# Rescheduling of the edge-sort batches beside the gather rounds, with the third sort's read-out and decode moved into the dense phase

A Trainium2 kernel in raw Bass, reviewed for correctness before it was run.

## The reference

~~~python
import numpy as np
import jax
import jax.numpy as jnp
def _softmax(x, axis=-1):
    return jax.nn.softmax(x, axis=axis)
def _gelu(x):
    return jax.nn.gelu(x, approximate=True)
def _silu(x):
    return jax.nn.silu(x)
def _sigmoid(x):
    return jax.nn.sigmoid(x)
def _layernorm(x, axis=-1, eps=1e-05):
    m = jnp.mean(x, axis=axis, keepdims=True)
    v = jnp.var(x, axis=axis, keepdims=True)
    return (x - m) / jnp.sqrt(v + eps)
def _scatter_add(tgt, idx, src, axis=0):
    return tgt.at[idx].add(src)
def _segment_sum(src, seg, n):
    return jax.ops.segment_sum(src, seg, n)
kernel_name = 'mk_gnn_preln_d2_gnn_r32_651906'
def setup_inputs(seed: int=0):
    np.random.seed(seed)
    _w = jnp.asarray
    def _rec_inputs():
        import jax
        import jax.numpy as jnp
        _gk = jax.random.key(seed)
        x = -0.0003713 + 1 * jax.random.normal(jax.random.fold_in(_gk, 1), (3125, 128), jnp.float32)
        src = jax.random.randint(jax.random.fold_in(_gk, 2), (50000,), 0, 3125, jnp.int32)
        dst = jax.random.randint(jax.random.fold_in(_gk, 3), (50000,), 0, 3125, jnp.int32)
        _o = jnp.argsort(dst, stable=True)
        src = src[_o]
        dst = dst[_o]
        edge_type_16 = jax.random.randint(jax.random.fold_in(_gk, 13), (50000,), 0, 16, jnp.int32)
        return (x, src, dst, edge_type_16)
    x, src, dst, edge_type_16 = _rec_inputs()
    def _L0_gnn_setup():
        import jax, jax.numpy as jnp
        import numpy as np
        N_NODES = 3125
        N_EDGES = 50000
        D = 128
        key = jax.random.key(seed)
        ks = jax.random.split(key, 6)
        feat = jax.random.normal(ks[0], (N_NODES, D), dtype=jnp.float32)
        src = jax.random.randint(ks[1], (N_EDGES,), 0, N_NODES, dtype=jnp.int32)
        dst = jax.random.randint(ks[2], (N_EDGES,), 0, N_NODES, dtype=jnp.int32)
        eps = jnp.zeros((1,), dtype=jnp.float32)
        scale = 1.0 / np.sqrt(D)
        W1 = jax.random.normal(ks[3], (D, D), dtype=jnp.float32) * scale
        b1 = jnp.zeros((D,), dtype=jnp.float32)
        W2 = jax.random.normal(ks[4], (D, D), dtype=jnp.float32) * scale
        b2 = jnp.zeros((D,), dtype=jnp.float32)
        return {'feat': feat, 'src': src, 'dst': dst, 'eps': eps, 'W1': W1, 'b1': b1, 'W2': W2, 'b2': b2}
    _L0_gnn_all = _L0_gnn_setup()
    _L0_gnn_in = {k: v for k, v in _L0_gnn_all.items() if k in ('eps', 'W1', 'b1', 'W2', 'b2')}
    del _L0_gnn_all
    def _L1_gnn_setup():
        import jax, jax.numpy as jnp
        import numpy as np
        N_NODES = 3125
        N_EDGES = 18750
        D_IN = 128
        D_OUT = 128
        N_REL = 16
        N_BASES = 8
        key = jax.random.key(seed)
        ks = jax.random.split(key, 6)
        x = jax.random.normal(ks[0], (N_NODES, D_IN), dtype=jnp.float32)
        edge_index = jax.random.randint(ks[1], (2, N_EDGES), 0, N_NODES, dtype=jnp.int64)
        edge_type = jax.random.randint(ks[2], (N_EDGES,), 0, N_REL, dtype=jnp.int64)
        b_lim = float(np.sqrt(6.0 / (D_IN + D_OUT)))
        c_lim = float(np.sqrt(6.0 / (N_REL + N_BASES)))
        w_lim = float(np.sqrt(6.0 / (D_IN + D_OUT)))
        bases = jax.random.uniform(ks[3], (N_BASES, D_IN, D_OUT), jnp.float32, -b_lim, b_lim)
        coefficients = jax.random.uniform(ks[4], (N_REL, N_BASES), jnp.float32, -c_lim, c_lim)
        w_self = jax.random.uniform(ks[5], (D_OUT, D_IN), jnp.float32, -w_lim, w_lim)
        return {'x': x, 'edge_index': edge_index, 'edge_type': edge_type, 'bases': bases, 'coefficients': coefficients, 'w_self': w_self}
    _L1_gnn_all = _L1_gnn_setup()
    _L1_gnn_in = {k: v for k, v in _L1_gnn_all.items() if k in ('bases', 'coefficients', 'w_self')}
    del _L1_gnn_all
    return {'x': x, 'src': src, 'dst': dst, 'edge_type_16': edge_type_16, 'L0_gnn_eps': _L0_gnn_in['eps'], 'L0_gnn_W1': _L0_gnn_in['W1'], 'L0_gnn_b1': _L0_gnn_in['b1'], 'L0_gnn_W2': _L0_gnn_in['W2'], 'L0_gnn_b2': _L0_gnn_in['b2'], 'L1_gnn_bases': _L1_gnn_in['bases'], 'L1_gnn_coefficients': _L1_gnn_in['coefficients'], 'L1_gnn_w_self': _L1_gnn_in['w_self']}
def reference(x, src, dst, edge_type_16, L0_gnn_eps, L0_gnn_W1, L0_gnn_b1, L0_gnn_W2, L0_gnn_b2, L1_gnn_bases, L1_gnn_coefficients, L1_gnn_w_self):
    import jax
    import jax.numpy as jnp
    def _L0_gnn_ref(feat, src, dst, eps, W1, b1, W2, b2):
        import jax, jax.numpy as jnp
        import numpy as np
        N_NODES = 3125
        N_EDGES = 50000
        D = 128
        msgs = feat[src]
        neigh = jax.ops.segment_sum(msgs, dst, num_segments=N_NODES)
        rst = (1.0 + eps[0]) * feat + neigh
        h = jax.nn.relu(rst @ W1 + b1)
        h = h @ W2 + b2
        return jax.nn.relu(h)
    def _L1_gnn_ref(x, edge_index, edge_type, bases, coefficients, w_self):
        import jax, jax.numpy as jnp
        import numpy as np
        N_NODES = 3125
        N_EDGES = 18750
        D_IN = 128
        D_OUT = 128
        N_REL = 16
        N_BASES = 8
        out = x @ w_self.T
        weights = jnp.einsum('rb,bio->rio', coefficients, bases)
        row, col = (edge_index[0], edge_index[1])
        xc = x[col]
        n_rel = weights.shape[0]
        msg = jnp.zeros((xc.shape[0], w_self.shape[0]), dtype=x.dtype)
        for r in range(n_rel):
            sel = (edge_type == r)[:, None]
            msg = msg + jnp.where(sel, xc @ weights[r], jnp.zeros((), x.dtype))
        out = out.at[row].add(msg)
        return out
    edge_index = jnp.stack([src, dst])
    h = jnp.maximum(_layernorm(x, axis=-1), 0.0)
    x = x + _L0_gnn_ref(h, src, dst, L0_gnn_eps, L0_gnn_W1, L0_gnn_b1, L0_gnn_W2, L0_gnn_b2)
    h = jnp.maximum(_layernorm(x, axis=-1), 0.0)
    x = x + _L1_gnn_ref(h, edge_index, edge_type_16, L1_gnn_bases, L1_gnn_coefficients, L1_gnn_w_self)
    return x
_drawn_inputs = setup_inputs
def setup_inputs(seed=0):
    import zlib
    import numpy as np
    out = dict(_drawn_inputs(seed))
    spreads = {'L0_gnn_b1': (0.0, 0.595), 'L0_gnn_b2': (0.0, 0.413)}
    factors = {}
    for name, (base, spread) in spreads.items():
        noise = np.random.default_rng([zlib.crc32(name.encode()), seed]).standard_normal(out[name].shape)
        drawn = base * np.exp(spread * noise) if base else spread * noise
        out[name] = jnp.asarray(drawn.astype(out[name].dtype))
    for name, factor in factors.items():
        out[name] = (out[name] * factor).astype(out[name].dtype)
    return out
~~~

## The kernel before

This version passed the check below.

Parts that the change does not touch are left out, as marked.

~~~python
import numpy as np
import concourse.bass as bass
from concourse import mybir
from contextlib import ExitStack
F32 = mybir.dt.float32
F16 = mybir.dt.float16
BF16 = mybir.dt.bfloat16
I32 = mybir.dt.int32
ALU = mybir.AluOpType
ACT = mybir.ActivationFunctionType
AX = mybir.AxisListType
N_NODES, N_EDGES, D, N_REL, N_BASES = 3125, 50000, 128, 16, 8
P = 128
TILES = 25
NP = N_NODES // TILES
DIV_MUL, DIV_SHIFT = 5243, 17
BUCKETS = -(-TILES // 2)
WIDE = 2 * NP
EC = 400
EP = N_EDGES // EC
SORTS = [(0, 0, 144, 8, 5), (0, 144, 256, 11, 4), (1, 0, 400, 4, 6)]
COLS = [cols for _, _, cols, _, _ in SORTS]
GROUP = [group for *_, group, _ in SORTS]
GROUPS = [groups for *_, groups in SORTS]
RING = [a * b for a, b in zip(GROUP, GROUPS)]
MOST = [(EP * cols + BUCKETS * (P - 1)) // P for cols in COLS]
ROUNDS = [-(-most // ring) for most, ring in zip(MOST, RING)]
CHUNKS = [rounds * ring for rounds, ring in zip(ROUNDS, RING)]
CHUNKS_BEFORE = [sum(CHUNKS[:s]) for s in range(3)]
COLS_BEFORE = [sum(COLS[:s]) for s in range(3)]
WIDEST = max(CHUNKS)
HOTS = [10, 11, 12]
assert all(ring % hots == 0 for ring, hots in zip(RING, HOTS))
GROW = [-(-group // 4) * 4 for group in GROUP]
BATCH = 8
BATCH_BUFS = 2
BESIDE_ROUNDS = [0, 3, 6]
PER_ROUND = [0] + [COLS[s] // (BATCH * BESIDE_ROUNDS[s]) // BATCH_BUFS * BATCH_BUFS for s in (1, 2)]
AHEAD = [COLS[s] // BATCH - BESIDE_ROUNDS[s] * PER_ROUND[s] for s in range(3)]
BATCHES_BEFORE = [c // BATCH for c in COLS_BEFORE]
assert all(n % BATCH_BUFS == 0 for n in PER_ROUND) and all(c % BATCH == 0 for c in COLS)
BIG = 1000.0
BANK = 512
BT = BANK // D
NBANK = -(-TILES // BT)
SPLIT = 112
EPS = 1e-5
BASES_FIRST = 6
Z_LAG = 6
def build(nc, x, src, dst, etype, eps, W1, b1, W2, b2, bases, coef, w_self, out):
    ctx = ExitStack()
    with ctx:
        def sb(name, shape, dt):
            return ctx.enter_context(nc.sbuf_tensor(name, shape, dt))
        def sem(name):
            return ctx.enter_context(nc.semaphore(name))
        h_table = nc.dram_tensor("h_table", [N_NODES, D], F32).ap()
        z_table = nc.dram_tensor("z_table", [N_NODES * N_REL, D], F32).ap()
        iota_i = sb("iota_i", [P, BANK], I32)
        pidx_i = sb("pidx_i", [P, 4], I32)
        iota_f = sb("iota_f", [P, BANK], F32)
        iota_h = sb("iota_h", [P, BANK], F16)
        iota_run = sb("iota_run", [P, P, BATCH], F16)
        pidx = sb("pidx", [P, 4], F32)
        ident = sb("ident", [P, P], F32)
        before = sb("before", [P, P], F32)
        ones = sb("ones", [P, P], F32)
        zeros_h = sb("zeros_h", [P, P], F16)
        w1_sb = sb("w1_sb", [D, D], F32)
        w2_sb = sb("w2_sb", [D, D], F32)
        ws_sb = sb("ws_sb", [D, D], F32)
        wsT = sb("wsT", [D, D], F32)
# ... lines 73 to 103 left out
        tile_of = sb("tile_of", [P, 4], F32)
        tile_off = [sb(f"tile_off{s}", [1, ROUNDS[s] * GROUPS[s], GROW[s]], I32) for s in range(3)]
        chunk_hot = sb("chunk_hot", [EP, BATCH_BUFS, BATCH, WIDEST], F16)
        place_hot = sb("place_hot", [EP, BATCH_BUFS, P, BATCH], F16)
        place_val_a = sb("place_val_a", [EP, BATCH_BUFS, P, BATCH], F16)
        place_val_b = sb("place_val_b", [EP, BATCH_BUFS, BATCH, P], F16)
        row_of = [sb(f"row_of{s}", [P, CHUNKS[s]], I32) for s in range(3)]
        key_of = [sb(f"key_of{s}", [P, CHUNKS[s]], F32) for s in range(3)]
        row_stage = sb("row_stage", [P, max(GROUPS), max(GROUP)], I32)
        gathered = sb("gathered", [P, max(RING), D], F32)
        node_hot = sb("node_hot", [P, max(HOTS), WIDE], F32)
# ... lines 115 to 131 left out
        ps = ctx.enter_context(nc.psum_tensor("ps", [P, 8, BANK], F32))
        psf = ps[:, :, :].rearrange("p b c -> p (b c)")
        LASTB = NBANK - 1
        USED = (TILES - BT * LASTB) * D
# ... lines 136 to 139 left out
        for w in CHUNKS:
            parts = [(0, 0, w, ps[:, 7, 0:w]), (1, 0, min(w, room), ps[:, LASTB, USED:USED + min(w, room)])]
            if w > room:
                parts.append((1, room, w, ps[:, 7, w:w + w - room]))
# ... lines 144 to 157 left out
        batch_used = sem("batch_used")
        sorted_read = sem("sorted_read")
        decoded = sem("decoded")
        staged = [[sem(f"staged{l}_{g}") for g in range(GROUPS[l])] for l in range(3)]
        begun = sem("begun")
        got = [[sem(f"got{l}_{g}") for g in range(GROUPS[l])] for l in range(3)]
        nhot_ready = sem("nhot_ready")
        nhot_used = sem("nhot_used")
# ... lines 166 to 168 left out
        centred = sem("centred")
        norm_ready = sem("norm_ready")
        h_ready = sem("h_ready")
        h_stored = sem("h_stored")
        rst_ready = sem("rst_ready")
        featT_ps = sem("featT_ps")
        featT_ready = sem("featT_ready")
        hid_ps = sem("hid_ps")
        hid_ready = sem("hid_ready")
        y_ps = sem("y_ps")
        y_used = sem("y_used")
        h2T_ps = sem("h2T_ps")
        h2T_ready = sem("h2T_ready")
        wsT_ps = sem("wsT_ps")
        wsT_ready = sem("wsT_ready")
        wrel_ready = sem("wrel_ready")
        z_ps = sem("z_ps")
        z_even, z_odd = sem("z_even"), sem("z_odd")
        z_stored = [sem(f"z_stored{s}") for s in range(4)]
        self_ps = sem("self_ps")
        self_used = sem("self_used")
        out_ready = sem("out_ready")
        out_stored = sem("out_stored")
        x_rows = x.rearrange("(p t) d -> p t d", t=TILES)
        h_rows = h_table.rearrange("(p t) d -> p t d", t=TILES)
        z_rows = z_table.rearrange("(p t r) d -> p t (r d)", t=TILES, r=N_REL)
        out_rows = out.rearrange("(p t) d -> p t d", t=TILES)
        PARTS = ((0, SPLIT), (SPLIT, NP))
        groups = [(BT * g, min(TILES, BT * (g + 1))) for g in range(NBANK)]
        def z_half(n):
            return psf[0:NP, (4 + 2 * (n % 2)) * BANK:(6 + 2 * (n % 2)) * BANK]
        def batches_ahead(engine, s, sort_batch, taken=0):
            buf = BATCHES_BEFORE[s] + taken
            turns = (AHEAD[s] - taken) // BATCH_BUFS
            if turns:
                with engine.Fori(0, turns) as r:
                    for b in range(BATCH_BUFS):
                        sort_batch(s, r * BATCH_BUFS + (taken + b), (buf + b) % BATCH_BUFS)
            for b in range(taken + turns * BATCH_BUFS, AHEAD[s]):
                sort_batch(s, b, (BATCHES_BEFORE[s] + b) % BATCH_BUFS)
        def rounds_beside(engine, s, group_work, sort_batch):
            if BESIDE_ROUNDS[s + 1]:
                with engine.Fori(0, BESIDE_ROUNDS[s + 1]) as r:
                    for g in range(GROUPS[s]):
                        group_work(s, g, r)
                        for b in range(g * PER_ROUND[s + 1] // GROUPS[s], (g + 1) * PER_ROUND[s + 1] // GROUPS[s]):
                            sort_batch(s + 1, r * PER_ROUND[s + 1] + (AHEAD[s + 1] + b),
                                       (BATCHES_BEFORE[s + 1] + AHEAD[s + 1] + b) % BATCH_BUFS)
        def rounds_rest(engine, s, group_work):
            beside = (BESIDE_ROUNDS + [0])[s + 1]
            if beside < ROUNDS[s]:
                with engine.Fori(beside, ROUNDS[s]) as r:
                    for g in range(GROUPS[s]):
                        group_work(s, g, r)
        block = ctx.enter_context(nc.Block())
        def stage_rows(sp, s):
            sp.wait_ge(decoded, s + 1)
            if s:
                for g in range(GROUPS[s]):
                    sp.wait_ge(nhot_used, CHUNKS_BEFORE[s] - RING[s - 1] + min((g + 1) * GROUP[s], RING[s - 1]) + RING[0])
                    sp.dma_start(row_stage[:, g, 0:GROUP[s]],
                                 row_of[s][:, g * GROUP[s]:(g + 1) * GROUP[s]]).then_inc(staged[s][g], 16)
            with nc.sync.Fori(min(s, 1), ROUNDS[s]) as r:
                for g in range(GROUPS[s]):
                    sp.wait_ge(nhot_used, r * RING[s] + (CHUNKS_BEFORE[s] + (g + 1) * GROUP[s] + RING[0] - RING[s]))
                    sp.dma_start(row_stage[:, g, 0:GROUP[s]],
                                 row_of[s][:, bass.ds(r * RING[s] + g * GROUP[s], GROUP[s])]).then_inc(staged[s][g], 16)
        @block.sync
        def _(sp):
            for t, d in ((dst_i, dst), (src_i, src)):
                sp.dma_start(t[:, :], d.rearrange("(p c) -> p c", c=EC)).then_inc(ld_edge, 16)
            for p0, p1 in PARTS:
                sp.dma_start(x_sb[p0:p1, :, :], x_rows[p0:p1, :, :]).then_inc(ld_x, 16)
            sp.dma_start(coef_sb[:, :], coef.rearrange("(o r) b -> o (r b)", o=1).to_broadcast([P, N_REL * N_BASES])).then_inc(ld_c, 16)
            sp.dma_start(bases_sb[:, :, :], bases.rearrange("b i o -> i b o")).then_inc(ld_c, 16)
            sp.dma_start(type_i[:, :], etype.rearrange("(p c) -> p c", c=EC)).then_inc(ld_type, 16)
            sp.dma_start(w1_sb[:, :], W1).then_inc(ld_w, 16)
            sp.dma_start(w2_sb[:, :], W2).then_inc(ld_w, 16)
            sp.dma_start(ws_sb[:, :], w_self).then_inc(ld_w, 16)
# ... lines 248 to 255 left out
            for t in range(TILES):
                for half in range(2):
                    slot = (2 * t + half) % 4
                    if half == 0:
                        sp.wait_ge(z_even, t + 1)
                    else:
                        sp.wait_ge(z_odd, t + 1)
                    for p0, p1 in PARTS:
# ... lines 264 to 273 left out
        def _(pool):
            pool.iota(iota_i[:, :], [[1, BANK]], base=0, channel_multiplier=0).then_inc(iota_done, 1)
            pool.iota(pidx_i[:, :], [[P, 4]], base=0, channel_multiplier=1).then_inc(iota_done, 1)
            def add_bases(b0, b1):
                for b in range(b0, b1):
                    base = bases_sb[:, b:b + 1, :].to_broadcast([D, N_REL, D])
                    share = coef_sb[:, :].rearrange("p (r b) -> p r b", b=N_BASES)[:, :, b:b + 1].to_broadcast([D, N_REL, D])
                    pool.tensor_tensor((w_part if b else w_rel)[:, :, :], base, share, ALU.mult).then_inc(wrel_ready, 1)
                    if b:
                        pool.wait_ge(wrel_ready, 2 * b)
# ... lines 284 to 296 left out
            for s in range(3):
                table = h_table if s < 2 else z_table
                if s == 2:
                    pool.wait_ge(nhot_used, RING[0] + CHUNKS_BEFORE[2])
                    add_bases(BASES_FIRST, N_BASES)
                    for q in range(3):
                        pool.wait_ge(z_stored[q], 32 * ((2 * TILES - q + 3) // 4))
                with nc.gpsimd.Fori(0, ROUNDS[s]) as r:
                    for g in range(GROUPS[s]):
                        if s < 2:
                            pool.wait_ge(h_stored, 32)
                        else:
                            pool.wait_ge(z_stored[3], 32 * ((2 * TILES - 3 + 3) // 4))
                        pool.wait_ge(staged[s][g], r * 16 + 16)
                        pool.sem_inc(begun, 1)
                        for i in range(GROUP[s]):
                            pool.indirect_dma_start(
                                gathered[:, g * GROUP[s] + i, :], None, table,
                                bass.IndirectOffsetOnAxis(ap=row_stage[:, g, i:i + 1], axis=0)).then_inc(got[s][g], 16)
        @block.scalar
        def _(act):
            done = 0
            def own(ins):
                nonlocal done
                ins.then_inc(a, 1)
                done += 1
                act.wait_ge(a, done)
            act.wait_ge(consts_done, 1)
            act.wait_ge(ld_x, 32)
            for t in range(TILES):
                last = nc.scalar.activation(h_sb[:, t, :], x_sb[:, t, :], ACT.Copy, accum_out=row_sum[:, t:t + 1])
            own(last)
            own(nc.scalar.activation(neg_mean[:, :, 0], row_sum[:, :], ACT.Copy, scale=-1.0 / D))
            for t in range(TILES):
                last = nc.scalar.activation(h_sb[:, t, :], x_sb[:, t, :], ACT.Square, bias=neg_mean[:, t, :],
                                            accum_out=square_sum[:, t:t + 1])
            own(last)
            nc.scalar.activation(sd[:, :], square_sum[:, :], ACT.Sqrt, bias=epsc[0:NP, :], scale=1.0 / D).then_inc(sd_ready, 1)
            def sort_batch(s, batch, buf):
                l, c0, *_ = SORTS[s]
                act.wait_ge(place_ready, batch + (BATCHES_BEFORE[s] + 1))
                for i in range(BATCH):
                    nc.scalar.activation(place_val_b[:, buf, i, :], place_hot[:, buf, :, i], ACT.Copy,
                                         scale=code_b[l][:, bass.ds(batch * BATCH + (c0 + i), 1)]).then_inc(val_ready, 1)
            batches_ahead(nc.scalar, 0, sort_batch)
            for s in (1, 2):
                batches_ahead(nc.scalar, s, sort_batch)
                with nc.scalar.Fori(0, BESIDE_ROUNDS[s]) as r:
                    for b in range(PER_ROUND[s]):
                        sort_batch(s, r * PER_ROUND[s] + (AHEAD[s] + b), (BATCHES_BEFORE[s] + AHEAD[s] + b) % BATCH_BUFS)
            for step in range(NBANK + Z_LAG):
                g = step - 1
                if 0 <= g < NBANK:
                    act.wait_ge(hid_ps, g + 1)
                    w = (groups[g][1] - groups[g][0]) * NP
                    nc.scalar.activation(hidT[:, 0:w], ps[:, 2, 0:w], ACT.Relu, bias=b1_sb[:, :]).then_inc(hid_ready, 1)
                g = step
                if 0 <= g < NBANK:
                    act.wait_ge(featT_ps, g + 1)
                    w = (groups[g][1] - groups[g][0]) * NP
                    nc.scalar.copy(featT[:, 0:w], ps[:, g % 2, 0:w]).then_inc(featT_ready, 1)
                g = step - 3
                if 0 <= g < NBANK:
                    a0, a1 = groups[g]
                    act.wait_ge(var_ready, g + 1)
                    nc.scalar.activation(sd[:, a0:a1], mv[:, a0:a1, 1], ACT.Sqrt, bias=epsc[0:NP, :]).then_inc(sd_ready, 1)
                g = step - 4
                if 0 <= g < NBANK:
                    a0, a1 = groups[g]
                    act.wait_ge(norm_ready, g + 1)
                    nc.scalar.activation(h_sb[:, a0:a1, :], h_sb[:, a0:a1, :], ACT.Relu).then_inc(h_ready, 1)
                g = step - 5
                if 0 <= g < NBANK:
                    a0, a1 = groups[g]
                    act.wait_ge(h2T_ps, g + 1)
                    nc.scalar.copy(h2T[:, a0 * NP:a1 * NP], ps[:, g % 2, 0:(a1 - a0) * NP]).then_inc(h2T_ready, 1)
                g = step - Z_LAG
                if 0 <= g < NBANK:
                    for t in range(*groups[g]):
                        n = 2 * t + 1
                        act.wait_ge(z_ps, n + 1)
                        if n >= 4:
                            act.wait_ge(z_stored[n % 4], 32 * (n // 4))
                        nc.scalar.copy(z_stage[:, n % 4, :], z_half(n)).then_inc(z_odd, 1)
        @block.vector
        def _(dve):
            done = 0
# ... lines 384 to 388 left out
            V = nc.vector
# ... lines 390 to 398 left out
            V.tensor_copy(iota_run[:, :, :],
                          iota_i[:, 0:P].rearrange("p (v o) -> p v o", o=1).to_broadcast([P, P, BATCH]))
            own(V.tensor_copy(pidx[:, :], pidx_i[:, :]))
            V.tensor_scalar(ident[:, :], iota_f[:, 0:P], pidx[:, 0:1], None, ALU.is_equal)
# ... lines 403 to 418 left out
            def rank_views(s):
                l, c0, cols, *_ = SORTS[s]
                cs = slice(c0, c0 + cols)
                row = (src_i if l == 0 else row_i)[:, cs]
                member_f = member_flat[:, 0:BUCKETS * cols]
                running_f = spare[0:EP, 0:BUCKETS * cols]
                return l, cs, row, low_i[:, cs], t0[:, cs], t1[:, cs], member_f, running_f
            def rank_count(s):
                l, cs, row, low, scr0, scr1, member_f, running_f = rank_views(s)
                cols = COLS[s]
                key = ends_i[l][:, cs]
                member = member_f.rearrange("p (b c) -> p b c", c=cols)
# ... lines 431 to 455 left out
                for q in range(4):
                    own(V.tensor_scalar(le_scr[:, :], upto[:, :], pidx[:, q:q + 1], 0.0, ALU.is_le, ALU.add,
                                        accum_out=tile_of[:, q:q + 1]))
                V.tensor_scalar(tile_of[:, :], tile_of[:, :], float(BUCKETS - 1), float(2 * D), ALU.min, ALU.mult).then_inc(tileof_ready, 1)
                own(V.tensor_tensor(need_f[:, :], upto[:, :], need_f[:, :], ALU.subtract))
                own(V.scalar_tensor_tensor(adjust[:, :], need_f[0:EP, :], float(P), lower[:, :], ALU.mult, ALU.add))
# ... lines 462 to 466 left out
            def rank_place(s):
                l, cs, row, low, scr0, scr1, member_f, running_f = rank_views(s)
                spot = pos_i[:, cs]
                member = member_f.rearrange("p (b c) -> p b c", c=COLS[s])
                running = running_f.rearrange("p (b c) -> p b c", c=COLS[s])
                for b in range(BUCKETS):
                    last = V.scalar_tensor_tensor(running[:, b, :], running[:, b, :], adjust[:, b:b + 1], member[:, b, :],
# ... lines 474 to 488 left out
                own(V.scalar_tensor_tensor(code_b[l][:, cs], scr0, -2048.0, scr1, ALU.add, ALU.add))
            def sort_batch(s, batch, buf):
                l, c0, *_ = SORTS[s]
                dve.wait_ge(batch_used, batch + (BATCHES_BEFORE[s] + 1))
                run = bass.ds(batch * BATCH + c0, BATCH)
                V.tensor_tensor(place_hot[:, buf, :, :], iota_run[0:EP, :, :],
                                place_h[l][:, run].rearrange("p (o c) -> p o c", o=1).to_broadcast([EP, P, BATCH]),
                                ALU.is_equal).then_inc(place_ready, 1)
                for i in range(BATCH):
                    V.tensor_scalar(chunk_hot[:, buf, i, 0:CHUNKS[s]], iota_h[0:EP, 0:CHUNKS[s]],
                                    chunk_f[l][:, bass.ds(batch * BATCH + (c0 + i), 1)], None, ALU.is_equal)
                dve.wait_ge(place_ready, batch + (BATCHES_BEFORE[s] + 1))
                V.tensor_tensor(place_val_a[:, buf, :, :], place_hot[:, buf, :, :],
                                code_a[l][:, run].rearrange("p (o c) -> p o c", o=1).to_broadcast([EP, P, BATCH]),
                                ALU.mult).then_inc(batch_ready, 1)
            def read_sorted(s):
                dve.wait_ge(batch_used, BATCH_BUFS + BATCHES_BEFORE[s] + COLS[s] // BATCH)
                if s:
                    dve.wait_ge(nhot_used, RING[0] + CHUNKS_BEFORE[s - 1] + BESIDE_ROUNDS[s] * RING[s - 1])
                w = CHUNKS[s]
                pa = ps[:, 7, 0:w]
# ... lines 510 to 512 left out
                for k, c0, c1, where in sort_regions[s]:
                    if k == 1:
                        last = V.tensor_scalar(s1[:, c0:c1], where, 2048.0, None, ALU.add)
                last.then_inc(sorted_read, 1)
                dve.wait_ge(sorted_read, s + 1)
                if s < 2:
                    V.memset(ps[:, LASTB, USED:BANK], 0.0)
            def decode(s):
                w = CHUNKS[s]
                own(V.tensor_tensor(s0[:, 0:w], s0[:, 0:w], s2[:, 0:w], ALU.add))
                own(V.tensor_scalar(s0[:, 0:w], s0[:, 0:w], 0.0, None, ALU.max))
                own(V.tensor_scalar(s2[:, 0:w], s0[:, 0:w], 4, 8, ALU.logical_shift_right, ALU.logical_shift_left))
                own(V.tensor_scalar(row_of[s][:, :], s1[:, 0:w], 4, None, ALU.logical_shift_right))
                V.tensor_tensor(row_of[s][:, :], row_of[s][:, :], s2[:, 0:w], ALU.add).then_inc(decoded, 1)
                dve.wait_ge(decoded, s + 1)
                own(V.tensor_scalar(s0[:, 0:w], s0[:, 0:w], 15, 4, ALU.bitwise_and, ALU.logical_shift_left))
                own(V.tensor_scalar(s1[:, 0:w], s1[:, 0:w], 15, None, ALU.bitwise_and))
                own(V.tensor_tensor(pad_f[:, 0:w], pad_f[:, 0:w], s0[:, 0:w], ALU.add))
                own(V.tensor_tensor(key_of[s][:, :], pad_f[:, 0:w], s1[:, 0:w], ALU.add))
            def node_hots(s, g, r):
                for i in range(GROUP[s]):
                    k = g * GROUP[s] + i
                    dve.wait_ge(nhot_used, r * RING[s] + (CHUNKS_BEFORE[s] + k + 1 + RING[0] - HOTS[s]))
                    V.tensor_scalar(node_hot[:, k % HOTS[s], :], iota_f[:, 0:WIDE], key_of[s][:, bass.ds(r * RING[s] + k, 1)],
                                    None, ALU.is_equal).then_inc(nhot_ready, 1)
            rank_count(0)
            rank_place(0)
            for b in range(BATCH_BUFS):
                sort_batch(0, b, b)
            dve.wait_ge(sd_ready, 1)
            V.reciprocal(rstd0[:, :, 0], sd[:, :]).then_inc(rstd0_ready, 1)
            batches_ahead(nc.vector, 0, sort_batch, BATCH_BUFS)
            read_sorted(0)
            decode(0)
            rank_count(1)
            for s in (1, 2):
                rank_place(s)
                batches_ahead(nc.vector, s, sort_batch)
                if s > 1:
                    dve.wait_ge(nhot_used, RING[0] + CHUNKS_BEFORE[s - 1])
                rounds_beside(nc.vector, s - 1, node_hots, sort_batch)
                read_sorted(s)
                decode(s)
                rounds_rest(nc.vector, s - 1, node_hots)
                if s < 2:
                    rank_count(s + 1)
            dve.wait_ge(ld_w, 96)
            own(V.tensor_scalar(eps1[:, :], eps1[:, :], 1.0, None, ALU.add))
            dve.wait_ge(nhot_used, RING[0] + CHUNKS_BEFORE[2])
            for g, (a0, a1) in enumerate(groups):
                V.scalar_tensor_tensor(h_sb[:, a0:a1, :], h_sb[:, a0:a1, :], eps1[0:NP, :],
                                       psf[0:NP, a0 * D:a1 * D].rearrange("p (t d) -> p t d", d=D),
                                       ALU.mult, ALU.add).then_inc(rst_ready, 1)
            for step in range(NBANK + Z_LAG):
                g = step - 2
                if 0 <= g < NBANK:
                    a0, a1 = groups[g]
                    y = y_sum[:, 0:a1 - a0, :]
                    dve.wait_ge(y_ps, g + 1)
                    V.tensor_tensor(y, ps[0:NP, 3, 0:(a1 - a0) * D].rearrange("p (t d) -> p t d", d=D),
                                    b2_sb[:, :, :].to_broadcast([NP, a1 - a0, D]), ALU.add).then_inc(y_used, 1)
                    dve.wait_ge(y_used, g + 1)
                    own(V.scalar_tensor_tensor(x_sb[:, a0:a1, :], y, 0.0, x_sb[:, a0:a1, :], ALU.max, ALU.add))
                    mean_var(a0, a1)
                g = step - 3
                if 0 <= g < NBANK:
                    norm(g + 1, *groups[g])
                g = step - Z_LAG
                if 0 <= g < NBANK:
                    for t in range(*groups[g]):
                        n = 2 * t
                        dve.wait_ge(z_ps, n + 1)
                        if n >= 4:
                            dve.wait_ge(z_stored[n % 4], 32 * (n // 4))
                        V.tensor_copy(z_stage[:, n % 4, :], z_half(n)).then_inc(z_even, 1)
            dve.wait_ge(wsT_ps, 1)
            V.tensor_copy(wsT[:, :], ps[:, 7, 0:D]).then_inc(wsT_ready, 1)
            for g, (a0, a1) in enumerate(groups):
                dve.wait_ge(self_ps, g + 1)
                V.tensor_tensor(x_sb[:, a0:a1, :], x_sb[:, a0:a1, :],
                                ps[0:NP, g, 0:(a1 - a0) * D].rearrange("p (t d) -> p t d", d=D), ALU.add).then_inc(self_used, 1)
            dve.wait_ge(self_used, NBANK)
            rounds_rest(nc.vector, 2, node_hots)
            dve.wait_ge(nhot_used, RING[0] + sum(CHUNKS))
            for g, (a0, a1) in enumerate(groups):
                V.tensor_tensor(x_sb[:, a0:a1, :], x_sb[:, a0:a1, :],
                                psf[0:NP, a0 * D:a1 * D].rearrange("p (t d) -> p t d", d=D), ALU.add).then_inc(out_ready, 1)
        @block.tensor
        def _(pe):
            T = nc.tensor
            pe.sem_inc(nhot_used, RING[0])
            pe.sem_inc(batch_used, BATCH_BUFS)
            pe.wait_ge(consts_done, 1)
            def zero_bank(b):
                return T.matmul(ps[:, b, :], zeros_h[:, :], iota_h[:, :], start=True, stop=False, skip_group_check=True)
            def rank_sums(l):
# ... lines 609 to 612 left out
                for q in range(-(-CHUNKS[l] // P)):
                    w = min(P, CHUNKS[l] - q * P)
                    last = T.matmul(ps[0:1, 7, q * P:q * P + w], tile_of[:, q:q + 1], ident[:, 0:w], start=True, stop=True)
                last.then_inc(tilerow_done, 1)
                pe.wait_ge(toff_ready, l + 1)
            def sort_batch(s, batch, buf):
                pe.wait_ge(batch_ready, batch + (BATCHES_BEFORE[s] + 1))
                for i in range(BATCH):
                    n = batch * BATCH + (COLS_BEFORE[s] + i + 1)
                    for k, c0, c1, where in sort_regions[s]:
                        if k:
                            pe.wait_ge(val_ready, n)
                        val = place_val_b[:, buf, i, :] if k else place_val_a[:, buf, :, i]
                        last = T.matmul(where, val, chunk_hot[:, buf, i, c0:c1], start=False, stop=False,
                                        skip_group_check=True)
                last.then_inc(batch_used, 1)
            def add_up(s, g, r):
                _, offs = nc.values_load_multi_w_load_instructions(
                    tile_off[s][0:1, bass.ds(r * GROUPS[s] + g, 1), 0:GROUP[s]].rearrange("p g i -> p (g i)"),
                    engines=[mybir.EngineType.PE], min_val=0, max_val=(BUCKETS - 1) * 2 * D,
                    skip_runtime_bounds_check_because="the row is cut to the last bucket")
                pe.wait_ge(got[s][g], r * (16 * GROUP[s]) + 16 * GROUP[s])
                for i in range(GROUP[s]):
                    k = g * GROUP[s] + i
                    pe.wait_ge(nhot_ready, r * RING[s] + (CHUNKS_BEFORE[s] + k + 1))
                    for half in range(2):
                        last = T.matmul(psf[0:NP, bass.ds(offs[i] + half * D, D)],
                                        node_hot[:, k % HOTS[s], half * NP:(half + 1) * NP], gathered[:, k, :],
                                        start=False, stop=False, skip_group_check=True)
                    last.then_inc(nhot_used, 1)
            rank_sums(0)
            for b in range(8):
                zero_bank(b)
            batches_ahead(nc.tensor, 0, sort_batch)
            pe.wait_ge(decoded, 1)
            rank_sums(1)
            zero_bank(7)
            for s in (1, 2):
                batches_ahead(nc.tensor, s, sort_batch)
                rounds_beside(nc.tensor, s - 1, add_up, sort_batch)
                pe.wait_ge(decoded, s + 1)
                rounds_rest(nc.tensor, s - 1, add_up)
                if s < 2:
                    rank_sums(s + 1)
                    zero_bank(7)
            pe.wait_ge(wrel_ready, 2 * N_BASES - 1)
            for step in range(NBANK + Z_LAG):
                g = step
                if 0 <= g < NBANK:
                    a0, a1 = groups[g]
                    pe.wait_ge(rst_ready, g + 1)
                    if g >= Z_LAG:
                        pe.wait_ge(h2T_ready, g - 5)
                    for t in range(a0, a1):
                        last = T.transpose(ps[:, g % 2, (t - a0) * NP:(t - a0 + 1) * NP], h_sb[:, t, :], ident[0:NP, 0:NP])
                    last.then_inc(featT_ps, 1)
                g = step - 2
                if 0 <= g < NBANK:
                    a0, a1 = groups[g]
                    pe.wait_ge(hid_ready, g + 1)
                    pe.wait_ge(rst_ready, min(NBANK, g + 4))
                    if g:
                        pe.wait_ge(y_used, g)
                    for t in range(a0, a1):
                        c = (t - a0) * D
                        last = T.matmul(ps[0:NP, 3, c:c + D], hidT[:, (t - a0) * NP:(t - a0 + 1) * NP], w2_sb[:, :],
                                        start=True, stop=True)
                    last.then_inc(y_ps, 1)
                g = step - 1
                if 0 <= g < NBANK:
                    w = (groups[g][1] - groups[g][0]) * NP
                    pe.wait_ge(rst_ready, min(NBANK, g + 3))
                    pe.wait_ge(ld_w, 96)
                    pe.wait_ge(featT_ready, g + 1)
                    if g:
                        pe.wait_ge(hid_ready, g)
                    T.matmul(ps[:, 2, 0:w], w1_sb[:, :], featT[:, 0:w], start=True, stop=True).then_inc(hid_ps, 1)
                g = step - 5
                if 0 <= g < NBANK:
                    a0, a1 = groups[g]
                    pe.wait_ge(h_ready, g + 2)
                    pe.wait_ge(featT_ready, min(NBANK, step))
                    if g >= 2:
                        pe.wait_ge(h2T_ready, g - 1)
                    for t in range(a0, a1):
                        last = T.transpose(ps[:, g % 2, (t - a0) * NP:(t - a0 + 1) * NP], h_sb[:, t, :], ident[0:NP, 0:NP])
                    last.then_inc(h2T_ps, 1)
                g = step - Z_LAG
                if 0 <= g < NBANK:
                    pe.wait_ge(h2T_ready, g + 1)
                    for t in range(*groups[g]):
                        for half in range(2):
                            if t:
                                pe.wait_ge(z_odd if half else z_even, t)
                            for q in range(2):
                                last = T.matmul(z_half(half)[:, q * BANK:(q + 1) * BANK], h2T[:, t * NP:(t + 1) * NP],
                                                w_rel[:, half * 8 + q * 4:half * 8 + q * 4 + 4, :], start=True, stop=True)
                            last.then_inc(z_ps, 1)
            pe.wait_ge(z_even, TILES)
            pe.wait_ge(z_odd, TILES)
            pe.wait_ge(ld_w, 96)
            T.transpose(ps[:, 7, 0:D], ws_sb[:, :], ident[:, :]).then_inc(wsT_ps, 1)
            pe.wait_ge(wsT_ready, 1)
            for g, (a0, a1) in enumerate(groups):
                for t in range(a0, a1):
                    last = T.matmul(ps[0:NP, g, (t - a0) * D:(t - a0 + 1) * D], h2T[:, t * NP:(t + 1) * NP], wsT[:, :],
                                    start=True, stop=True)
                last.then_inc(self_ps, 1)
            pe.wait_ge(self_used, NBANK)
            for b in range(NBANK):
                zero_bank(b)
            rounds_rest(nc.tensor, 2, add_up)
_INS = ["x", "src", "dst", "edge_type_16", "L0_gnn_eps", "L0_gnn_W1", "L0_gnn_b1", "L0_gnn_W2", "L0_gnn_b2",
        "L1_gnn_bases", "L1_gnn_coefficients", "L1_gnn_w_self"]
def kernel(**inputs):
    import concourse.bacc as _bacc
    from concourse.bass_utils import run_bass_kernel_spmd as _run
    nc = _bacc.Bacc("TRN2", target_bir_lowering=False, num_devices=1)
    arrays, args = {}, []
    for name in _INS:
        a = np.ascontiguousarray(inputs[name])
        arrays[f"in_{name}"] = a
        args.append(nc.dram_tensor(f"in_{name}", a.shape, mybir.dt.from_np(a.dtype), kind="ExternalInput").ap())
    out = nc.dram_tensor("out", (N_NODES, D), F32, kind="ExternalOutput").ap()
# ... lines 737 to 740 left out
~~~

## The change

The change reschedules the sort batches of the next edge block beside the rounds of the current one. The batches that no round covers now run between two runs of rounds, at a point set by `BETWEEN`, and the last group of each round carries no batch. The scalar engine's batches become one plain loop per sort. The third sort's read-out and decode move behind the layer-0 accumulation, so that the first MLP matmuls need not wait for them; the tensor engine waits on `sorted_read` before z overwrites banks 4 to 7.

~~~diff
--- before.py
+++ after.py
@@ -34,12 +34,13 @@
 GROW = [-(-group // 4) * 4 for group in GROUP]
 BATCH = 8
 BATCH_BUFS = 2
 BESIDE_ROUNDS = [0, 3, 6]
+BETWEEN = [0, 0, 3]
 PER_ROUND = [0] + [COLS[s] // (BATCH * BESIDE_ROUNDS[s]) // BATCH_BUFS * BATCH_BUFS for s in (1, 2)]
-AHEAD = [COLS[s] // BATCH - BESIDE_ROUNDS[s] * PER_ROUND[s] for s in range(3)]
+ALONE = [COLS[s] // BATCH - BESIDE_ROUNDS[s] * PER_ROUND[s] for s in range(3)]
 BATCHES_BEFORE = [c // BATCH for c in COLS_BEFORE]
-assert all(n % BATCH_BUFS == 0 for n in PER_ROUND) and all(c % BATCH == 0 for c in COLS)
+assert all(n % BATCH_BUFS == 0 for n in PER_ROUND + ALONE[1:]) and all(c % BATCH == 0 for c in COLS)
 BIG = 1000.0
 BANK = 512
 BT = BANK // D
 NBANK = -(-TILES // BT)
@@ -196,25 +197,33 @@
         PARTS = ((0, SPLIT), (SPLIT, NP))
         groups = [(BT * g, min(TILES, BT * (g + 1))) for g in range(NBANK)]
         def z_half(n):
             return psf[0:NP, (4 + 2 * (n % 2)) * BANK:(6 + 2 * (n % 2)) * BANK]
-        def batches_ahead(engine, s, sort_batch, taken=0):
-            buf = BATCHES_BEFORE[s] + taken
-            turns = (AHEAD[s] - taken) // BATCH_BUFS
+        def batches_alone(engine, s, sort_batch, taken=0):
+            first = BETWEEN[s] * PER_ROUND[s] + taken
+            last = BETWEEN[s] * PER_ROUND[s] + ALONE[s]
+            turns = (last - first) // BATCH_BUFS
             if turns:
                 with engine.Fori(0, turns) as r:
                     for b in range(BATCH_BUFS):
-                        sort_batch(s, r * BATCH_BUFS + (taken + b), (buf + b) % BATCH_BUFS)
-            for b in range(taken + turns * BATCH_BUFS, AHEAD[s]):
+                        sort_batch(s, r * BATCH_BUFS + (first + b), (BATCHES_BEFORE[s] + first + b) % BATCH_BUFS)
+            for b in range(first + turns * BATCH_BUFS, last):
                 sort_batch(s, b, (BATCHES_BEFORE[s] + b) % BATCH_BUFS)
         def rounds_beside(engine, s, group_work, sort_batch):
-            if BESIDE_ROUNDS[s + 1]:
-                with engine.Fori(0, BESIDE_ROUNDS[s + 1]) as r:
+            between = BETWEEN[s + 1]
+            for r0, r1 in ((0, between), (between, BESIDE_ROUNDS[s + 1])):
+                if r0 == between:
+                    batches_alone(engine, s + 1, sort_batch)
+                if r0 == r1:
+                    continue
+                taken = ALONE[s + 1] if r0 == between else 0
+                with engine.Fori(r0, r1) as r:
                     for g in range(GROUPS[s]):
                         group_work(s, g, r)
-                        for b in range(g * PER_ROUND[s + 1] // GROUPS[s], (g + 1) * PER_ROUND[s + 1] // GROUPS[s]):
-                            sort_batch(s + 1, r * PER_ROUND[s + 1] + (AHEAD[s + 1] + b),
-                                       (BATCHES_BEFORE[s + 1] + AHEAD[s + 1] + b) % BATCH_BUFS)
+                        share = [min(k, GROUPS[s] - 1) * PER_ROUND[s + 1] // (GROUPS[s] - 1) for k in (g, g + 1)]
+                        for b in range(*share):
+                            sort_batch(s + 1, r * PER_ROUND[s + 1] + (taken + b),
+                                       (BATCHES_BEFORE[s + 1] + taken + b) % BATCH_BUFS)
         def rounds_rest(engine, s, group_work):
             beside = (BESIDE_ROUNDS + [0])[s + 1]
             if beside < ROUNDS[s]:
                 with engine.Fori(beside, ROUNDS[s]) as r:
@@ -337,14 +346,13 @@
                 act.wait_ge(place_ready, batch + (BATCHES_BEFORE[s] + 1))
                 for i in range(BATCH):
                     nc.scalar.activation(place_val_b[:, buf, i, :], place_hot[:, buf, :, i], ACT.Copy,
                                          scale=code_b[l][:, bass.ds(batch * BATCH + (c0 + i), 1)]).then_inc(val_ready, 1)
-            batches_ahead(nc.scalar, 0, sort_batch)
+            batches_alone(nc.scalar, 0, sort_batch)
             for s in (1, 2):
-                batches_ahead(nc.scalar, s, sort_batch)
-                with nc.scalar.Fori(0, BESIDE_ROUNDS[s]) as r:
-                    for b in range(PER_ROUND[s]):
-                        sort_batch(s, r * PER_ROUND[s] + (AHEAD[s] + b), (BATCHES_BEFORE[s] + AHEAD[s] + b) % BATCH_BUFS)
+                with nc.scalar.Fori(0, COLS[s] // BATCH // BATCH_BUFS) as r:
+                    for b in range(BATCH_BUFS):
+                        sort_batch(s, r * BATCH_BUFS + b, (BATCHES_BEFORE[s] + b) % BATCH_BUFS)
             for step in range(NBANK + Z_LAG):
                 g = step - 1
                 if 0 <= g < NBANK:
                     act.wait_ge(hid_ps, g + 1)
@@ -540,31 +548,33 @@
             for b in range(BATCH_BUFS):
                 sort_batch(0, b, b)
             dve.wait_ge(sd_ready, 1)
             V.reciprocal(rstd0[:, :, 0], sd[:, :]).then_inc(rstd0_ready, 1)
-            batches_ahead(nc.vector, 0, sort_batch, BATCH_BUFS)
+            batches_alone(nc.vector, 0, sort_batch, BATCH_BUFS)
             read_sorted(0)
             decode(0)
             rank_count(1)
             for s in (1, 2):
                 rank_place(s)
-                batches_ahead(nc.vector, s, sort_batch)
                 if s > 1:
                     dve.wait_ge(nhot_used, RING[0] + CHUNKS_BEFORE[s - 1])
                 rounds_beside(nc.vector, s - 1, node_hots, sort_batch)
-                read_sorted(s)
-                decode(s)
-                rounds_rest(nc.vector, s - 1, node_hots)
                 if s < 2:
+                    read_sorted(s)
+                    decode(s)
+                    rounds_rest(nc.vector, s - 1, node_hots)
                     rank_count(s + 1)
             dve.wait_ge(ld_w, 96)
             own(V.tensor_scalar(eps1[:, :], eps1[:, :], 1.0, None, ALU.add))
             dve.wait_ge(nhot_used, RING[0] + CHUNKS_BEFORE[2])
             for g, (a0, a1) in enumerate(groups):
                 V.scalar_tensor_tensor(h_sb[:, a0:a1, :], h_sb[:, a0:a1, :], eps1[0:NP, :],
                                        psf[0:NP, a0 * D:a1 * D].rearrange("p (t d) -> p t d", d=D),
                                        ALU.mult, ALU.add).then_inc(rst_ready, 1)
+            read_sorted(2)
             for step in range(NBANK + Z_LAG):
+                if step == Z_LAG + 1:
+                    decode(2)
                 g = step - 2
                 if 0 <= g < NBANK:
                     a0, a1 = groups[g]
                     y = y_sum[:, 0:a1 - a0, :]
@@ -642,18 +652,17 @@
                     last.then_inc(nhot_used, 1)
             rank_sums(0)
             for b in range(8):
                 zero_bank(b)
-            batches_ahead(nc.tensor, 0, sort_batch)
+            batches_alone(nc.tensor, 0, sort_batch)
             pe.wait_ge(decoded, 1)
             rank_sums(1)
             zero_bank(7)
             for s in (1, 2):
-                batches_ahead(nc.tensor, s, sort_batch)
                 rounds_beside(nc.tensor, s - 1, add_up, sort_batch)
-                pe.wait_ge(decoded, s + 1)
-                rounds_rest(nc.tensor, s - 1, add_up)
                 if s < 2:
+                    pe.wait_ge(decoded, s + 1)
+                    rounds_rest(nc.tensor, s - 1, add_up)
                     rank_sums(s + 1)
                     zero_bank(7)
             pe.wait_ge(wrel_ready, 2 * N_BASES - 1)
             for step in range(NBANK + Z_LAG):
@@ -699,8 +708,9 @@
                     last.then_inc(h2T_ps, 1)
                 g = step - Z_LAG
                 if 0 <= g < NBANK:
                     pe.wait_ge(h2T_ready, g + 1)
+                    pe.wait_ge(sorted_read, 3)
                     for t in range(*groups[g]):
                         for half in range(2):
                             if t:
                                 pe.wait_ge(z_odd if half else z_even, t)
~~~

## The check

The check is the build for the chip, then a run in the instruction-level simulator with its race detector on. The run must end, and the outputs must be finite and agree with the reference within bounds. The ways it can end:

A. it passes
B. a data race: two accesses to the same memory (SBUF, PSUM or DRAM) that nothing orders, a PSUM bank conflict among them
C. a semaphore race: a wait that different increments can meet, or an increment or clear that is not ordered with a wait and can change what the wait sees
D. deadlock or hang: instructions wait on each other for ever, whether the build finds the cycle, the simulator stops, or the run times out
E. NaN or inf turns up in an output or on the way
F. wrong values: finite, but they differ from the reference by more than the check allows
G. a read of memory that was never written or still holds another tile's data, or an access out of bounds
H. the build refuses the kernel: no space, an operand or instruction that the hardware rules do not allow, or a check of the builder such as low-precision accumulation
I. the chip stops the program with an error

## The review, before the run

**Constants.** `CHUNKS` is [160, 264, 408], `PER_ROUND` is [0, 10, 8] and `ALONE` is [18, 2, 2]. `BATCHES_BEFORE` is [0, 18, 50], `BESIDE_ROUNDS` is [0, 3, 6] and `BETWEEN` is [0, 0, 3]. The new parity assert holds.

**Least trusted place: `rounds_beside` when `BETWEEN` is 0.** The loop runs over `((0, between), (between, BESIDE_ROUNDS[s + 1]))`.
- For the second sort the pairs are (0, 0) and (0, 3), because `between` is 0.
- The test `if r0 == between:` holds for both pairs, and it stands before `if r0 == r1: continue`. `batches_alone(engine, 1, ...)` is therefore emitted twice.
- Vector and tensor each run batches 0, 1, 0, 1, then 2 to 31, which is 34 batches.
- Scalar has its own loop, `Fori(0, COLS[s] // BATCH // BATCH_BUFS)`, and runs 32.

For the third sort the pairs are (0, 3) and (3, 6). Only the second matches, giving batches 0–23, 24–25 and 26–49, which is correct.

**What the repeat does to the buffers.** `read_sorted(0)` has waited for `batch_used` >= 20 before the second sort starts.
- The first pass of batches 0 and 1 waits for 19 and 20, and raises `place_ready` and `batch_ready` to 20.
- The repeated batch 0 waits again for `batch_used` >= 0 + 19, which was already met. Nothing new from PE or scalar is awaited.
- Vector then rewrites `place_hot[:, 0]`, `chunk_hot[:, 0]` and `place_val_a[:, 0]`.
- Scalar's batch 0 reads `place_hot[:, 0]` once `place_ready` >= 19. PE's batch 0 reads `chunk_hot[:, 0]` and `place_val_a[:, 0]` once `batch_ready` >= 19.
- No semaphore orders those reads before the second writes. This is a write-after-read race in SBUF, whatever the timing and even though the rewritten values are equal.

The repeated batch's own `dve.wait_ge(place_ready, 19)` is stale too, so `place_val_a` may read `place_hot` before the new write has landed. The Trainium skill's "VectorE: DVE Perf Modes" says that the DRAIN after an op does not make a same-engine read-after-write safe.

The skew persists. Scalar's batch 2 waits for `place_ready` >= 21, which the repeated batch 0 meets. It then overwrites `place_val_b[:, 0]` while PE may still be reading batch 0 from it. Later vector waits on `batch_used` are two increments too weak in both remaining sorts.

**Values.** If the run went on, the repeated matmuls with `start=False` would add the codes of 16 columns twice, giving wrong rows and keys. That shows only after `read_sorted(1)`, later than the race.

**Deadlock.** Every surplus is of increments: 52 on `place_ready` and `batch_ready` after the second sort, and 54 on `batch_used` against a wait for 52. No wait starves.

**Semaphore race.** `place_ready` and `batch_ready` are raised by vector alone, `val_ready` by scalar alone and `batch_used` by PE alone. The counts are off, but increments do not compete.

**Checked and found safe.**
- First sort: `taken=2` on vector gives batches 2–17, and scalar and PE run 0–17.
- `share` gives 0, 2, 5, 7, 10, 10 for five groups and 0, 2, 5, 8, 8 for four. All batches are covered, in the same order on vector and PE.
- `ROUNDS[1]` is 6 and equals `BESIDE_ROUNDS[2]`, so the dropped `rounds_rest` for block 1 was empty.
- `read_sorted(2)` reads bank 7 and the tail of bank 6. The `featT` and `h2T` transposes and the MLP use banks 0–3, and z uses banks 4–7 behind `pe.wait_ge(sorted_read, 3)`.
- `decode(2)` precedes the vector's `rounds_rest(2)`, and `stage_rows` waits for `decoded`. Possible aliasing of its scratch with the z buffers is in lines not shown.
- Shapes, dtypes and operand forms are unchanged, so the build has no new reason to refuse.

Chances: A 2%, B 86%, C 3%, D 2%, E 1%, F 4%, G 1%, H 1%, I 0%.

Forecast: B.

## The result

The version failed with a data race.

~~~text
RaceCondition: Single-core race (core 0)
WRITE(place_hot) without proper synchronization with prior op READ(place_hot) which is Activation instruction #197, but this WRITE is only synchronized with Activation instructions through #196.
Prior Instruction I-1076 : ACT Activation out=[dt.float16@place_val_b_set:[[2048, 125], [1, 128]]] in=[dt.float16@place_hot_set:[[2048, 125], [8, 128]], 0, dt.float32@code_b0_set:R[Activation_tmp_1074][[400, 125], [1, 1]], 0] func=ActivationFunctionType.Copy  update:S[val_ready]++1
Current Instruction I-1914 : DVE TensorTensor wait:S[batch_used]>=19 out=[dt.float16@place_hot_set:[[2048, 125], [1, 1024]]] in=[dt.float16@iota_run_set:[[1024, 125], [1, 1024]], dt.float16@place_h0_set+144:[[400, 125], [0, 128], [1, 8]]] op=AluOpType.is_equal  update:S[place_ready]++1
~~~

## The repair

A later version passed the same check. Against the failing version:

~~~diff
--- before.py
+++ after.py
@@ -204,24 +204,23 @@
             turns = (last - first) // BATCH_BUFS
             if turns:
                 with engine.Fori(0, turns) as r:
                     for b in range(BATCH_BUFS):
                         sort_batch(s, r * BATCH_BUFS + (first + b), (BATCHES_BEFORE[s] + first + b) % BATCH_BUFS)
             for b in range(first + turns * BATCH_BUFS, last):
                 sort_batch(s, b, (BATCHES_BEFORE[s] + b) % BATCH_BUFS)
         def rounds_beside(engine, s, group_work, sort_batch):
             between = BETWEEN[s + 1]
-            for r0, r1 in ((0, between), (between, BESIDE_ROUNDS[s + 1])):
-                if r0 == between:
+            for r0, r1, taken in ((0, between, 0), (between, BESIDE_ROUNDS[s + 1], ALONE[s + 1])):
+                if taken:
                     batches_alone(engine, s + 1, sort_batch)
                 if r0 == r1:
                     continue
-                taken = ALONE[s + 1] if r0 == between else 0
                 with engine.Fori(r0, r1) as r:
                     for g in range(GROUPS[s]):
                         group_work(s, g, r)
                         share = [min(k, GROUPS[s] - 1) * PER_ROUND[s + 1] // (GROUPS[s] - 1) for k in (g, g + 1)]
                         for b in range(*share):
                             sort_batch(s + 1, r * PER_ROUND[s + 1] + (taken + b),
                                        (BATCHES_BEFORE[s + 1] + taken + b) % BATCH_BUFS)
         def rounds_rest(engine, s, group_work):
             beside = (BESIDE_ROUNDS + [0])[s + 1]
~~~

## Which parts matter

Each of these was run through the same check:

- only the part of the repair at lines 213 to 214 (from `for r0, r1 in ((0, between), (between, BESIDE_ROUNDS[s + 1])):`) of the failing version: passed the check

## Why

The fault is in how `rounds_beside` decides when to run the batches that no round covers:

- `for r0, r1 in ((0, between), (between, BESIDE_ROUNDS[s + 1])):`
- `if r0 == between:` followed by `batches_alone(engine, s + 1, sort_batch)`

The test is meant to pick the second pair. It recognises that pair by its start value, which is unique only if `between` is not 0. `BETWEEN` is [0, 0, 3], so for the second sort the pairs are (0, 0) and (0, 3), and both start at 0. The `continue` for an empty pair stands after the call, so the empty pair emits the batches too. For the third sort the pairs are (0, 3) and (3, 6), and only the second matches.

`ALONE[1]` is 2. Vector and tensor therefore run batches 0, 1, 0, 1, 2 to 31. Scalar does not use `rounds_beside`; its own loop runs batches 0 to 31 once.

The tool's message follows by counting.

1. Before the second sort, scalar issues 25 + 1 + 25 + 1 = 52 activations for the layer norm and 18 × 8 = 144 for the first sort, 196 in all. Activation #197 is thus the first one of batch 0 of the second sort. Its read of `place_hot` has no offset and a step of 8, which is buffer 0 with `i` = 0.
2. Before any of this, `read_sorted(0)` made vector wait for `batch_used` >= 2 + 18 = 20. Through the tensor engine's `val_ready` waits, that covers scalar through #196.
3. The writing TensorTensor reads `place_h0_set+144` and waits for `batch_used` >= 0 + 18 + 1 = 19, so it is batch 0 of the second sort. The first emission of that batch comes before #197, which needs its `place_ready` increment. The write that comes after #197 is the second emission.
4. The repeated wait for 19 was already met at 20, so it brings no news of scalar. Vector still knows scalar only through #196, as the message says.

The damage does not stop at buffer 0. The repeat raises `place_ready` to 21, the value scalar's batch 2 waits for, so that batch can read `place_hot` before vector has written batch 2 there. Vector's later `batch_used` waits are two increments weak. The tensor engine makes the additions for 16 columns twice, since its matmuls use `start=False`. The message shows none of these; it names one race.

The repair carries `taken` in the tuple, 0 for the first pair and `ALONE[s + 1]` for the second, and tests `if taken:`. The second sort then emits its two batches once, before rounds 0 to 2, and the third sort is unchanged.

The part at lines 213 to 214, run by itself, passed. The removed line `taken = ALONE[s + 1] if r0 == between else 0` is only tidied away: for every pair that gets past the `continue` it gives the same value as the tuple.

This is a cure. The surplus batches disappear, and with them both the broken ordering and the double sums. The passing run also shows that the other rescheduling in the change, such as the moved `read_sorted(2)` and `decode(2)`, meets the check.

The evidence does not settle which further conflicts the checker would have listed, or how far the outputs would have been off.

## On a chip

Yes, by the code: whatever the timing, the tensor engine would accumulate the matmuls of two surplus batches with `start=False`, and scalar's batch 2 could read the wrong contents of `place_hot`, so rows and keys would be wrong. The Trainium skill's "PSUM — Partial Sum Buffer" states that a matmul without the first-matmul flag adds where the written bit is set. Not run on a chip.

## The review in hindsight

The review found the fault, the letter and the exact buffer. The deciding step was to put the real values of `BETWEEN` into the tuple: "For the second sort the pairs are (0, 0) and (0, 3), because `between` is 0", and to notice that the call stands before the `continue`. It then compared batch counts per engine, 34 against 32, and saw that the repeated wait for 19 had already been met.

The message matches its first named conflict, vector's rewrite of `place_hot[:, 0]` against scalar's read. The other conflicts it lists, on `chunk_hot`, `place_val_a` and `place_val_b`, are consistent with the code, but no run shows them.

One step was left undone. Counting scalar's activations, 52 + 144 = 196, would have fixed the last instruction vector knows of.

## What to carry to other kernels

When a loop over ranges picks out one range by comparing a bound, put in every configured value, zero and empty ranges included, and check that the test holds exactly once. When one schedule is spelled out separately on several engines, list the batch numbers each engine runs and compare the totals. A wait computed from a batch number adds no new ordering if the same engine issues that batch a second time, because the count was already reached; a surplus of increments can then show as a race or as wrong values rather than as a hang.
